# A change to a kernel

A Trainium2 kernel in raw Bass. Each change is traced through the code before it is run; then its result is given, and at the end why.

## The inputs

From the reference program:

~~~python
kernel_name = 'mk_conv_seq_d1_conv_nchw256_r4_f70084'
_drawn_inputs = setup_inputs
def setup_inputs(seed: int=0):
    np.random.seed(seed)
    _w = jnp.asarray
    def _rec_inputs():
        import jax
        import jax.numpy as jnp
        _gk = jax.random.key(seed)
        x = -0.0002091 + 1 * jax.random.normal(jax.random.fold_in(_gk, 1), (32, 64, 56, 56), jnp.float32)
        return x
    x = _rec_inputs()
    def _L0_conv_setup():
        import jax, jax.numpy as jnp
        import numpy as np
        EPS = 1e-05
        def _conv3x3(x, w, stride=1):
            return jax.lax.conv_general_dilated(x, w, window_strides=(stride, stride), padding=((1, 1), (1, 1)), dimension_numbers=('NCHW', 'OIHW', 'NCHW'))
        def _bn(x, gamma, beta, mean, var):
            inv = gamma * jax.lax.rsqrt(var + EPS)
            return x * inv[None, :, None, None] + (beta - mean * inv)[None, :, None, None]
        key = jax.random.key(seed)
        ks = jax.random.split(key, 11)
        N, C, H, W = (32, 64, 56, 56)
        x = jax.random.normal(ks[0], (N, C, H, W), dtype=jnp.float32)
        fan = C * 9
        w1 = jax.random.normal(ks[1], (C, C, 3, 3), dtype=jnp.float32) / np.sqrt(fan)
        w2 = jax.random.normal(ks[2], (C, C, 3, 3), dtype=jnp.float32) / np.sqrt(fan)
        g1 = jax.random.uniform(ks[3], (C,), dtype=jnp.float32, minval=0.5, maxval=1.5)
        b1 = jax.random.normal(ks[4], (C,), dtype=jnp.float32) * 0.1
        m1 = jax.random.normal(ks[5], (C,), dtype=jnp.float32) * 0.1
        v1 = jax.random.uniform(ks[6], (C,), dtype=jnp.float32, minval=0.5, maxval=1.5)
        g2 = jax.random.uniform(ks[7], (C,), dtype=jnp.float32, minval=0.5, maxval=1.5)
        b2 = jax.random.normal(ks[8], (C,), dtype=jnp.float32) * 0.1
        m2 = jax.random.normal(ks[9], (C,), dtype=jnp.float32) * 0.1
        v2 = jax.random.uniform(ks[10], (C,), dtype=jnp.float32, minval=0.5, maxval=1.5)
        return {'x': x, 'w1': w1, 'g1': g1, 'b1': b1, 'm1': m1, 'v1': v1, 'w2': w2, 'g2': g2, 'b2': b2, 'm2': m2, 'v2': v2}
    _L0_conv_all = _L0_conv_setup()
    _L0_conv_in = {k: v for k, v in _L0_conv_all.items() if k in ('w1', 'g1', 'b1', 'm1', 'v1', 'w2', 'g2', 'b2', 'm2', 'v2')}
    del _L0_conv_all
    return {'x': x, 'L0_conv_w1': _L0_conv_in['w1'], 'L0_conv_g1': _L0_conv_in['g1'], 'L0_conv_b1': _L0_conv_in['b1'], 'L0_conv_m1': _L0_conv_in['m1'], 'L0_conv_v1': _L0_conv_in['v1'], 'L0_conv_w2': _L0_conv_in['w2'], 'L0_conv_g2': _L0_conv_in['g2'], 'L0_conv_b2': _L0_conv_in['b2'], 'L0_conv_m2': _L0_conv_in['m2'], 'L0_conv_v2': _L0_conv_in['v2']}
def setup_inputs(seed=0):
    import zlib
    import numpy as np
    out = dict(_drawn_inputs(seed))
    spreads = {}
    factors = {}
    for name, (base, spread) in spreads.items():
        noise = np.random.default_rng([zlib.crc32(name.encode()), seed]).standard_normal(out[name].shape)
        drawn = base * np.exp(spread * noise) if base else spread * noise
        out[name] = jnp.asarray(drawn.astype(out[name].dtype))
    for name, factor in factors.items():
        out[name] = (out[name] * factor).astype(out[name].dtype)
    return out
~~~

## The kernel

This version passes the check below. Lines that stand in the diff are not repeated here, as marked.

~~~python
from contextlib import ExitStack
import concourse.bass as bass
from concourse import mybir
F32 = mybir.dt.float32
F32R = mybir.dt.float32r
ALU = mybir.AluOpType
ACT = mybir.ActivationFunctionType
EPS = 1e-5
# ... lines 9 to 16 stand in the diff
    H, W = ROWS, COLUMNS
    P = 2 * C
    NQ = H // 2
    NP = NQ + 1
    WQ = W // 2
    assert P == 128 and N % 4 == 0 and N > 8
    HALF1 = ((0, (NP + 1) // 2), ((NP + 1) // 2, NP))
    HALF2 = ((0, NQ // 2), (NQ // 2, NQ))
    MAXN = HALF1[0][1] * WQ
    HPLANE = NP * (WQ + 1) + 1
    XPLANE = NQ * (WQ + 1) + 1
    RUN = NQ * (WQ + 1)
    with ExitStack() as ctx:
        def sb(name, shape, dt=F32):
            return ctx.enter_context(nc.sbuf_tensor(name, shape, dt))
        def sem(name):
            return ctx.enter_context(nc.semaphore(name))
        x_sb = sb("x_sb", [P, XBUFS, 2 * (XPLANE + 1)])
        x_outer = sb("x_outer", [P, 2, RUN])
        x_inner = sb("x_inner", [P, TBUFS, 2, RUN])
        x_hi = sb("x_hi", [P, 2, 4, NQ, WQ], F32R)
        x_lo = sb("x_lo", [P, 2, 4, NQ, WQ], F32R)
        hidden = sb("hidden", [P, 2 * (HPLANE + 1)])
        t_inner = sb("t_inner", [P, 2, NP, WQ])
        t_outer = sb("t_outer", [P, 2, NP, WQ])
        ti_hi = sb("ti_hi", [P, 2, NP, WQ], F32R)
        ti_lo = sb("ti_lo", [P, 2, NP, WQ], F32R)
        h_hi = sb("h_hi", [P, 2, 2, NP, WQ], F32R)
        h_lo = sb("h_lo", [P, 2, 2, NP, WQ], F32R)
# ... lines 46 to 62 stand in the diff
        psum = ctx.enter_context(nc.psum_tensor("psum", [P, 2, 4, 512], F32))
# ... lines 64 to 83 stand in the diff
        xhi_ready = {"inner": sem("xhi_inner"), "outer": sem("xhi_outer")}
        xlo_ready = {"inner": sem("xlo_inner"), "outer": sem("xlo_outer")}
        th_ready, hhi_ready, hlo_ready = (
            {which: sem(f"{what}_{which}") for which in ("t1", "t2", "outer")} for what in ("th", "hhi", "hlo"))
        inner = {1: sem("inner1"), 2: sem("inner2")}
        z_ready = {1: sem("z1_ready"), 2: sem("z2_ready")}
        res_ready = sem("res_ready")
        joined = {1: sem("joined1"), 2: sem("joined2")}
        outer = {1: sem("outer1"), 2: sem("outer2")}
        hidden_ready = sem("hidden_ready")
        out_ready = sem("out_ready")
        stored = [sem("stored_a"), sem("stored_b")]
        x_rows = x.rearrange("n p c r -> n (p c) r")
        out_rows = out.rearrange("n p c s (h r) -> n (p c) h s r", h=2)
        hid_data = hidden[:, 0:2 * (HPLANE + 1)].rearrange("p (s r) -> p s r", s=2)[:, :, 0:NP * (WQ + 1)] \
            .rearrange("p s (r c) -> p s r c", c=WQ + 1)
        hid_cols = hidden[:, 0:2 * HPLANE].rearrange("p (s r) -> p s r", s=2)[:, :, 0:NP * (WQ + 1)] \
            .rearrange("p s (r c) -> p s r c", c=WQ + 1)
        def wait(eng, semaphore, value):
            if isinstance(value, int) and value <= 0:
# ... lines 104 to 110 stand in the diff
                    step(turn * 4 + (2 + k), (2 + k) % 4)
            for s in range(N - 6, N + 2):
                step(s, s % 4)
        def is_step(s, number):
# ... lines 115 to 123 stand in the diff
                done[0] += 1
                ins.then_inc(semaphore, 1)
# ... lines 126 to 168 stand in the diff
            full, places = (x_outer[:], slice(0, 2)) if which == "outer" else (x_inner[:, k], slice(2, 4))
            return full.rearrange("p s (j c) -> p s j c", c=WQ + 1)[:, :, :, 0:WQ], places
        def x_part(t, k, places):
            return t[:, k % 2, places]
        def until(n, k):
            return (n - k % 2) * 8 + 16
        def hidden_rows(half):
            return slice(0, NP) if half is None else slice(*HALF1[half])
        def hidden_parts(which, b, half=None):
            rows = hidden_rows(half)
            if which != "outer":
# ... lines 180 to 185 stand in the diff
            eng.dma_start(x_sb[:, k % XBUFS, :], x_rows[n]).then_inc(x_in[k % XBUFS], 16)
        block = ctx.enter_context(nc.Block())
        @block.sync
        def _(sp):
            def store(n, half):
                wait(sp, out_ready, 2 * n + half + 1)
# ... lines 192 to 203 stand in the diff
                    wait(sp, tx_ready["outer"], s + 3 - XBUFS)
                    load(sp, s + 2, k + 2)
                if there_is(s, s - 2):
                    store(s - 2, 0)
                    store(s - 2, 1)
                if not isinstance(s, int) or 0 <= s < N - 3:
                    wait(sp, res_ready, 2 * s)
                    load_even(s + 3, (k + 3) % 4)
            run(sp, step)
            for half in range(2):
# ... lines 214 to 261 stand in the diff
                cells = runs(x_sb[:, k % XBUFS], 0, XPLANE + 1).rearrange("p s (j c) -> p s j c", c=WQ + 1)
# ... lines 263 to 275 stand in the diff
            def join(conv, n, half, before):
                r0, r1 = (HALF1, HALF2)[conv - 1][half]
                width = (r1 - r0) * WQ
                dve.wait_ge(z_ready[conv], 2 * n + half + 1)
                dve.wait_ge(inner[conv], 2 * (2 * n + half) + 2)
                wait(dve, *((hidden_ready if before[0] == 1 else out_ready), 2 * before[1] + half + 1))
                t1 = psum[:, half, SUM_T1, 0:width].unsqueeze(1).broadcast_to((P, 2, width))
                nc.vector.tensor_tensor(psum[:, half, EVEN:ODD + 1, 0:width], t1, z[:, half, :, 0:width],
                                        ALU.add).then_inc(joined[conv], 1)
# ... lines 285 to 296 stand in the diff
                rows = hidden_rows(half)
                wait(dve, hlo_ready["outer"], n)
                nc.vector.tensor_tensor(t_outer[:, :, rows], hid_cols[:, :, rows, 0:WQ],
# ... lines 300 to 306 stand in the diff
                ka, kl = (k + 1) % 4, (k + 3) % 4
                if is_step(s, N):
                    sum_hidden(N - 1, 0)
                    difference_hidden(N - 1, 0)
                    outer_hidden(N - 1, 0)
                    split_hidden("t1", N - 1, kl % 2, 0)
                    split_hidden("t2", N - 1, kl % 2, 0)
                    sum_hidden(N - 1, 1)
                    difference_hidden(N - 1, 1)
                    join(2, N - 2, 1, before_conv2(N - 2))
                    split_hidden("outer", N - 1, kl % 2, 0)
                    outer_hidden(N - 1, 1)
                    split_hidden("t1", N - 1, kl % 2, 1)
                    split_hidden("t2", N - 1, kl % 2, 1)
                    join(2, N - 1, 0, before_conv2(N - 1))
                    split_hidden("outer", N - 1, kl % 2, 1)
                    return
                if last:
                    sum_hidden(s - 1)
                if there_is(s, s - 2):
# ... lines 327 to 337 stand in the diff
                if now:
                    join(1, s, 1, (2, s - 2))
                if ahead:
# ... lines 341 to 377 stand in the diff
            def residual(n, k, half):
                j0, j1 = HALF2[half]
                width = (j1 - j0) * WQ
                before = before_conv2(n)
                act.wait_ge(joined[before[0]], 2 * before[1] + half + 1)
                for i, bank, share in ((0, SUM_T1, 0.5), (1, SUM_T2, -0.5)):
                    ins = nc.scalar.activation(psum[:, half, bank, 0:width].rearrange("p (j q) -> p j q", q=WQ),
                                               x_full("inner", k)[0][:, i, j0:j1], ACT.Copy, scale=share)
                ins.then_inc(res_ready, 1)
            def high_hidden(which, n, b, half=None):
                full, hi, _ = hidden_parts(which, b, half)
                act.wait_ge(th_ready[which], n + 1 + (half or 0))
                wait(act, *((inner[2], 4 * n) if which != "outer" else (outer[2], 2 * (n - 1))))
                nc.scalar.activation(hi, full, ACT.Copy).then_inc(hhi_ready[which], 1)
            def copy_sum(conv, n, half):
                r0, r1 = (HALF1, HALF2)[conv - 1][half]
# ... lines 394 to 404 stand in the diff
                wait(act, th_ready["outer"], n)
                src = psum[:, half, EVEN:ODD + 1, 0:(k1 - k0) * WQ].rearrange("p s (r q) -> p s r q", q=WQ)
                if half == 0:
                    relu(slice(0, C), 0, src[:, :, 0, :])
                    relu(slice(0, P), slice(1, k1), src[:, :, 1:, :]).then_inc(hidden_ready, 1)
                else:
                    end = k1 - k0 - 1
                    relu(slice(C, P), NP - 1, src[:, :, end, :])
                    relu(slice(0, P), slice(k0, NP - 1), src[:, :, 0:end, :]).then_inc(hidden_ready, 1)
            def relu_out(n, half):
                j0, j1 = HALF2[half]
                act.wait_ge(outer[2], 2 * n + half + 1)
                wait(act, stored[half], 16 * n)
                nc.scalar.activation(out_sb[:, half], psum[:, half, EVEN:ODD + 1, 0:(j1 - j0) * WQ],
                                     ACT.Relu).then_inc(out_ready, 1)
            def step(s, k):
                ahead, now, last = there_is(s, s + 1), there_is(s, s), there_is(s, s - 1)
                ka, kl = (k + 1) % 4, (k + 3) % 4
                if is_step(s, N):
                    residual(N - 1, kl, 0)
                    high_hidden("t1", N - 1, kl % 2, 0)
                    high_hidden("t2", N - 1, kl % 2, 0)
                    relu_hidden(N - 1, 1)
                    high_hidden("outer", N - 1, kl % 2, 0)
                    relu_out(N - 2, 0)
                    copy_sum(2, N - 1, 0)
                    high_hidden("t1", N - 1, kl % 2, 1)
                    high_hidden("t2", N - 1, kl % 2, 1)
                    residual(N - 1, kl, 1)
                    high_hidden("outer", N - 1, kl % 2, 1)
                    relu_out(N - 2, 1)
# ... lines 436 to 457 stand in the diff
                if there_is(s, s - 2):
                    relu_out(s - 2, 1)
                if last:
                    high_hidden("outer", s - 1, kl % 2)
# ... lines 462 to 472 stand in the diff
                    high_x("outer", s + 1, ka)
                if last:
                    copy_sum(2, s - 1, 1)
            run(act, step)
        @block.tensor
        def _(pe):
            def sum_products(conv, half, i, bank, passes, onto):
                r0, r1 = (HALF1, HALF2)[conv - 1][half]
                width = (r1 - r0) * WQ
                whole = 1 - half if conv == 1 else 0
                todo = [(far, t, w) for far in (whole, 1 - whole) for t, w in passes]
                for at, (far, t, w) in enumerate(todo):
                    j0, j1 = r0 + far, r1 + far
                    skipped = 0
# ... lines 487 to 499 stand in the diff
                    hi, lo = x_hi[:, b, place], x_lo[:, b, place]
                elif i in (1, 2):
                    hi, lo = ti_hi[:, i - 1], ti_lo[:, i - 1]
                else:
# ... lines 504 to 518 stand in the diff
                for bank in (EVEN, ODD):
                    nc.tensor.matmul(psum[:, half, bank, 0:MAXN], hidden[:, 0:P], hidden[:, 0:MAXN],
                                     start=True, stop=True).then_inc(bits_set, 1)
# ... lines 522 to 528 stand in the diff
                    for half in range(2):
# ... lines 530 to 538 stand in the diff
                    if store:
# ... lines 540 to 554 stand in the diff
    import concourse.bacc as bacc
    from concourse.bass_utils import run_bass_kernel_spmd
    given = {name: np.asarray(a) for name, a in inputs.items()}
    batch, channels, height, width = given["x"].shape
    planes = np.transpose(given["x"].reshape(batch, channels, height // 2, 2, width // 2, 2), (0, 3, 1, 5, 2, 4))
    even = np.pad(planes[:, :, :, 0], ((0, 0),) * 4 + ((0, 1),)).reshape(batch, 2, channels, -1)
# ... lines 561 to 573 stand in the diff
    out = nc.dram_tensor("out_dram", (batch, 2, channels, 2, height * width // 4), F32, kind="ExternalOutput").ap()
    residual_block(nc, dram["x"], dram["w1"], dram["w2"], dram["params"], out)
    result = run_bass_kernel_spmd(nc, [{f"{name}_dram": a for name, a in arrays.items()}], core_ids=[0])
    found = result.results[0]["out_dram"].reshape(batch, 2, channels, 2, height // 2, width // 2)
    return np.ascontiguousarray(np.transpose(found, (0, 2, 4, 1, 5, 3))).reshape(batch, channels, height, width)
~~~

## The check

Each version is built for the chip and then run in the instruction-level simulator with its race detector on. The run must end, and the outputs must be finite and agree with the reference within bounds. A version can fail by a data race, a semaphore race, a deadlock, NaN or inf, wrong values, a read of memory that it has not written, or a refusal by the build. The simulator fills memory that was never written with NaN and refuses most reads of bytes that still belong to an earlier tile.

## Change 1, to the kernel above

~~~diff
--- before.py
+++ after.py
@@ -9,8 +9,10 @@
 XBUFS = 2
 ROWS, COLUMNS = 56, 56
 TBUFS = 4
+X_BLOCKS = ((0, 0, 1, 0), (0, 1, 0, 0), (0, 1, 1, 1), (1, 0, 0, 1), (1, 0, 1, 2), (1, 1, 0, 2))
+HID_BLOCKS = ((0, 0, 0, 1), (0, 0, 1, 0), (0, 1, 0, 0), (1, 0, 1, 2), (1, 1, 0, 2), (1, 1, 1, 1))
 OUTER = {1: {3: 0, 0: 1}, 2: {3: 0, 0: 1}}
-WARM_UP = 5
+WARM_UP = 2
 EVEN, ODD, SUM_T1, SUM_T2 = range(4)
 def residual_block(nc, x, w1, w2, params, out):
     N, _, C, _ = x.shape
@@ -46,17 +48,16 @@
         z = sb("z", [P, 2, 2, MAXN])
         out_sb = sb("out_sb", [P, 2, 2, (NQ // 2) * WQ])
         spare = {1: z[:].rearrange("p h s r -> p (h s r)"), 2: out_sb[:].rearrange("p h s r -> p (h s r)")}
-        def scratch(conv, at, kinds):
-            size = kinds * 3 * C
-            return spare[conv][:, at:at + size].rearrange("p (k h c) -> p k h c", k=kinds, h=3)
-        w_raw = {conv: scratch(conv, 0, 3) for conv in (1, 2)}
-        bn = sb("bn", [P, 8 + 4 * C])
-        var = sb("var", [P, 2 + 2 * C])
-        inv = sb("inv", [P, 2 + 2 * C])
-        tmp = sb("tmp", [P, 2 + 2 * C])
+        w_raw = {conv: spare[conv][:, 0:6 * P].rearrange("p (k f c) -> p k f c", k=3, f=2) for conv in (1, 2)}
+        w_sum = {conv: spare[conv][:, 6 * P:8 * P].rearrange("p (f c) -> p f c", f=2) for conv in (1, 2)}
+        COLS = 2 + C
+        bn = sb("bn", [P, 2 * COLS + 4])
+        gamma = bn[:, COLS:2 * COLS]
+        var = sb("var", [P, COLS])
+        inv = sb("inv", [P, COLS])
+        tmp = sb("tmp", [P, COLS])
+        half_inv = sb("half_inv", [P, COLS])
         bias = sb("bias", [P, 2])
-        g_t = {conv: scratch(conv, 9 * C, 4) for conv in (1, 2)}
-        g_sum = {conv: scratch(conv, 21 * C, 1)[:, 0] for conv in (1, 2)}
         wmat = {1: sb("w1_mat", [P, 4, 2, P]), 2: sb("w2_mat", [P, 4, 2, P])}
         w_hi = {1: sb("w1_hi", [P, 4, 2, P], F32R), 2: sb("w2_hi", [P, 4, 2, P], F32R)}
         w_lo = {1: sb("w1_lo", [P, 4, 2, P], F32R), 2: sb("w2_lo", [P, 4, 2, P], F32R)}
@@ -64,20 +65,19 @@
         x_in = [sem(f"x_in{i}") for i in range(XBUFS)]
         w_in = {1: sem("w1_in"), 2: sem("w2_in")}
         bn_in = sem("bn_in")
-        mat_zeroed = sem("mat_zeroed")
         zeroed = sem("zeroed")
         bits_set = sem("bits_set")
+        bn_step = sem("bn_step")
         var_ready = sem("var_ready")
         std_ready = sem("std_ready")
         inv_ready = sem("inv_ready")
-        bn_step = {1: sem("bn_step1"), 2: sem("bn_step2")}
-        scale_ready = {1: sem("scale1_ready"), 2: sem("scale2_ready")}
         bias_ready = sem("bias_ready")
+        w2_scaled = sem("w2_scaled")
         prep = {1: sem("prep1"), 2: sem("prep2")}
         outer_taps = {1: sem("outer_taps1"), 2: sem("outer_taps2")}
-        sets = ("inner1", "outer1", "all2")
-        mat_filled, mat_ready, whi_ready, wlo_ready = (
-            {which: sem(f"{what}_{which}") for which in sets} for what in ("filled", "mat", "whi", "wlo"))
+        whi_ready = {1: sem("whi1"), 2: sem("whi2")}
+        wlo_ready = {1: sem("wlo1"), 2: sem("wlo2")}
+        first_sum = sem("first_sum")
         even_in = [sem(f"even_in{i}") for i in range(TBUFS)]
         summed = [sem(f"summed{i}") for i in range(TBUFS)]
         tx_ready = {"inner": sem("tx_inner"), "outer": sem("tx_outer")}
@@ -104,7 +104,7 @@
                 return
             eng.wait_ge(semaphore, value)
         def run(eng, step):
-            for s in (-1, 0, 1):
+            for s in (0, 1):
                 step(s, s % 4)
             with eng.Fori(0, (N - 8) // 4) as turn:
                 for k in range(4):
@@ -115,9 +115,6 @@
             return isinstance(s, int) and s == number
         def there_is(s, image):
             return not isinstance(s, int) or 0 <= image < N
-        X_BLOCKS = ((0, 0, 1, 0), (0, 1, 0, 0), (0, 1, 1, 1), (1, 0, 0, 1), (1, 0, 1, 2), (1, 1, 0, 2))
-        HID_BLOCKS = ((0, 0, 0, 1), (0, 0, 1, 0), (0, 1, 0, 0), (1, 0, 1, 2), (1, 1, 0, 2), (1, 1, 1, 1))
-        FILTERS = {"inner1": (1, slice(1, 3)), "outer1": (1, slice(0, 4, 3)), "all2": (2, slice(0, 4))}
         def chain(eng, semaphore):
             done = [0]
             def after(ins):
@@ -126,43 +123,24 @@
                 eng.wait_ge(semaphore, done[0])
             return after
         def double_inner_filters(eng, conv, after):
-            w, g, total = w_raw[conv], g_t[conv], g_sum[conv]
-            after(eng.tensor_tensor(total[:], w[:, :, 0, :], w[:, :, 2, :], ALU.add))
-            eng.tensor_tensor(g[:, 1], total[:], w[:, :, 1, :], ALU.add)
-            after(eng.tensor_tensor(g[:, 2], total[:], w[:, :, 1, :], ALU.subtract))
+            w, mat, total = w_raw[conv], wmat[conv], w_sum[conv]
+            after(eng.tensor_tensor(total, w[:, 0], w[:, 2], ALU.add))
+            eng.tensor_tensor(mat[:, 2], total, w[:, 1], ALU.subtract).then_inc(prep[conv], 1)
+            eng.tensor_tensor(mat[:, 1], total, w[:, 1], ALU.add).then_inc(prep[conv], 1)
         def double_outer_filters(conv):
-            nc.scalar.wait_ge(w_in[conv], 16)
-            nc.scalar.activation(g_t[conv][:, 0], w_raw[conv][:, :, 0, :], ACT.Copy, scale=2.0)
-            nc.scalar.activation(g_t[conv][:, 3], w_raw[conv][:, :, 2, :], ACT.Copy,
+            nc.scalar.activation(wmat[conv][:, 0], w_raw[conv][:, 0], ACT.Copy, scale=2.0)
+            nc.scalar.activation(wmat[conv][:, 3], w_raw[conv][:, 2], ACT.Copy,
                                  scale=-2.0).then_inc(outer_taps[conv], 1)
-        def fill_matrix(copy, which, blocks):
-            conv, filters = FILTERS[which]
-            for far, ki, mo, kh in blocks:
-                half = slice(ki * C, ki * C + C)
-                ins = copy(wmat[conv][half, filters, far, mo * C:mo * C + C], g_t[conv][half, filters, kh, :])
-            ins.then_inc(mat_filled[which], 1)
-        def scale_matrix(eng, which):
-            conv, filters = FILTERS[which]
-            eng.wait_ge(mat_filled[which], 1)
-            eng.wait_ge(scale_ready[conv], 1)
-            part = wmat[conv][:, filters].rearrange("p i f (s c) -> p i (f s) c", c=C)
-            row = inv[:, 2 + (conv - 1) * C:2 + conv * C]
-            scale = row.unsqueeze(1).unsqueeze(1).broadcast_to((P, part.shape[1], 4, C))
-            eng.tensor_tensor(part, part, scale, ALU.mult).then_inc(mat_ready[which], 1)
-        def high_weights(which):
-            conv, part = FILTERS[which]
-            nc.scalar.wait_ge(mat_ready[which], 1)
-            nc.scalar.activation(w_hi[conv][:, part], wmat[conv][:, part], ACT.Copy).then_inc(whi_ready[which], 1)
-        def low_weights(eng, which):
-            conv, part = FILTERS[which]
-            eng.wait_ge(whi_ready[which], 1)
-            eng.tensor_tensor(w_lo[conv][:, part], wmat[conv][:, part], w_hi[conv][:, part].bitcast(F32),
-                              ALU.subtract).then_inc(wlo_ready[which], 1)
-        def newton_step(eng, after, part):
-            after(eng.tensor_tensor(tmp[:, part], inv[:, part], inv[:, part], ALU.mult))
-            after(eng.tensor_tensor(tmp[:, part], tmp[:, part], var[:, part], ALU.mult))
-            after(eng.tensor_scalar(tmp[:, part], tmp[:, part], -0.5, 1.5, ALU.mult, ALU.add))
-            after(eng.tensor_tensor(inv[:, part], inv[:, part], tmp[:, part], ALU.mult))
+        def high_weights(conv):
+            nc.scalar.wait_ge(prep[conv], 3)
+            nc.scalar.wait_ge(outer_taps[conv], 1)
+            nc.scalar.activation(w_hi[conv][:], wmat[conv][:], ACT.Copy).then_inc(whi_ready[conv], 1)
+        def low_weights(eng, conv):
+            eng.wait_ge(whi_ready[conv], 1)
+            eng.tensor_tensor(w_lo[conv][:], wmat[conv][:], w_hi[conv][:].bitcast(F32),
+                              ALU.subtract).then_inc(wlo_ready[conv], 1)
+        def landed(n, k):
+            return (n - k) * (16 // TBUFS) + (16 if k else 0)
         def runs(cells, first, step):
             return cells[:, first:first + 2 * step].rearrange("p (s r) -> p s r", s=2)[:, :, 0:RUN]
         def x_full(which, k):
@@ -180,6 +158,8 @@
                 i = ("t1", "t2").index(which)
                 return t_inner[:, i, rows], ti_hi[:, i, rows], ti_lo[:, i, rows]
             return t_outer[:, :, rows], h_hi[:, b, :, rows], h_lo[:, b, :, rows]
+        def splits(which, n):
+            return n + 1 if which == "outer" else n
         def before_conv2(n):
             return (2, n - 1) if isinstance(n, int) and n == N - 1 else (1, n + 1)
         def load(eng, n, k):
@@ -192,12 +172,11 @@
                 sp.dma_start(out_rows[n][:, half], out_sb[:, half]).then_inc(stored[half], 16)
             def load_even(n, k):
                 sp.dma_start(x_inner[:, k, 0], x_rows[n][:, 0:RUN]).then_inc(even_in[k], 16)
+            load(sp, 0, 0)
             sp.dma_start(bn[:], params).then_inc(bn_in, 16)
-            load(sp, 0, 0)
-            load_even(0, 0)
+            load_even(1, 1)
+            load(sp, 1, 1)
             sp.dma_start(w_raw[2], w2).then_inc(w_in[2], 16)
-            load(sp, 1, 1)
-            load_even(1, 1)
             load_even(2, 2)
             def step(s, k):
                 if not isinstance(s, int) or 0 <= s < N - 2:
@@ -214,48 +193,56 @@
                 sp.wait_ge(stored[half], 16 * N)
         @block.gpsimd
         def _(pool):
-            nc.gpsimd.memset(wmat[1][:], 0.0).then_inc(mat_zeroed, 1)
             nc.gpsimd.memset(hidden[:], 0.0).then_inc(zeroed, 1)
-            nc.gpsimd.memset(wmat[2][:], 0.0).then_inc(mat_zeroed, 1)
             def add_odd(n, k):
-                pool.wait_ge(even_in[k], (n - k) * (16 // TBUFS) + 16)
+                pool.wait_ge(even_in[k], landed(n, k))
                 odd = x_rows[n][:, XPLANE + 1:XPLANE + 1 + RUN]
                 pool.dma_start(x_inner[:, k, 0], odd, accum_op=ALU.add).then_inc(summed[k], 16)
-            add_odd(0, 0)
-            after, row = chain(pool, bn_step[2]), slice(2 + C, 2 + 2 * C)
-            pool.wait_ge(inv_ready, 2)
-            newton_step(pool, after, row)
-            after(pool.tensor_tensor(inv[:, row], inv[:, row], bn[:, 8 + C:8 + 2 * C], ALU.mult))
-            pool.tensor_scalar(inv[:, row], inv[:, row], 0.5, None, ALU.mult).then_inc(scale_ready[2], 1)
-            scale_matrix(pool, "inner1")
-            scale_matrix(pool, "outer1")
-            after = chain(pool, prep[2])
+            after = chain(pool, bn_step)
+            pool.wait_ge(std_ready, 1)
+            pool.wait_ge(inv_ready, 1)
+            after(pool.tensor_tensor(tmp[:], inv[:], inv[:], ALU.mult))
+            after(pool.tensor_tensor(tmp[:], tmp[:], var[:], ALU.mult))
+            after(pool.tensor_scalar(tmp[:], tmp[:], -0.5, 1.5, ALU.mult, ALU.add))
+            after(pool.tensor_tensor(inv[:], inv[:], tmp[:], ALU.mult))
+            after(pool.tensor_tensor(inv[:], inv[:], gamma, ALU.mult))
+            pool.tensor_scalar(half_inv[:], inv[:], 0.5, None, ALU.mult)
+            after(pool.tensor_tensor(bias[:], bn[:, 2 * COLS + 2:], inv[:, 0:2], ALU.mult))
+            pool.tensor_tensor(bias[:], bn[:, 2 * COLS:2 * COLS + 2], bias[:], ALU.subtract).then_inc(bias_ready, 1)
+            add_odd(1, 1)
             pool.wait_ge(w_in[2], 16)
-            double_inner_filters(pool, 2, after)
-            scale_matrix(pool, "all2")
+            pool.wait_ge(bn_step, 6)
+            part = w_raw[2].rearrange("p k f (s c) -> p (k f) s c", c=C)
+            scale = half_inv[:, 2:].unsqueeze(1).unsqueeze(1).broadcast_to((P, 6, 2, C))
+            pool.tensor_tensor(part, part, scale, ALU.mult).then_inc(w2_scaled, 1)
+            pool.wait_ge(w2_scaled, 1)
+            double_inner_filters(pool, 2, chain(pool, prep[2]))
             def step(s, k):
-                if is_step(s, 0):
-                    low_weights(pool, "all2")
                 if there_is(s, s + 2):
                     add_odd(s + 2, (k + 2) % 4)
             run(pool, step)
         @block.vector
         def _(dve):
+            dve.wait_ge(bn_in, 16)
+            nc.vector.tensor_scalar(var[:], bn[:, 0:COLS], EPS, None, ALU.add).then_inc(var_ready, 1)
             dve.wait_ge(w_in[1], 16)
             double_inner_filters(dve, 1, chain(dve, prep[1]))
-            dve.wait_ge(mat_zeroed, 1)
-            fill_matrix(nc.vector.tensor_copy, "inner1", X_BLOCKS)
-            after, part, row = chain(dve, bn_step[1]), slice(0, 2 + C), slice(2, 2 + C)
+            def first_x():
+                dve.wait_ge(x_in[0], 16)
+                cells = runs(x_sb[:, 0], 0, XPLANE + 1).rearrange("p s (j c) -> p s j c", c=WQ + 1)
+                planes = x_full("inner", 0)[0]
+                nc.vector.tensor_tensor(planes[:, 1], cells[:, 1, :, 0:WQ], cells[:, 0, :, 0:WQ],
+                                        ALU.subtract).then_inc(tx_ready["inner"], 1)
+                nc.vector.tensor_tensor(planes[:, 0], cells[:, 0, :, 0:WQ], cells[:, 1, :, 0:WQ],
+                                        ALU.add).then_inc(first_sum, 1)
+                cells = x_sb[:, 0, 0:2 * XPLANE].rearrange("p (s r) -> p s r", s=2)[:, :, 0:RUN] \
+                    .rearrange("p s (j c) -> p s j c", c=WQ + 1)
+                nc.vector.tensor_tensor(t_outer[:, :, 0:NQ], cells[:, :, :, 0:WQ], cells[:, :, :, 1:WQ + 1],
+                                        ALU.subtract).then_inc(tx_ready["outer"], 1)
             dve.wait_ge(std_ready, 1)
-            nc.vector.reciprocal(inv[:, part], inv[:, part]).then_inc(inv_ready, 1)
-            nc.vector.reciprocal(inv[:, 2 + C:], inv[:, 2 + C:]).then_inc(inv_ready, 1)
-            dve.wait_ge(inv_ready, 1)
-            newton_step(dve, after, part)
-            nc.vector.tensor_tensor(inv[:, 0:2], inv[:, 0:2], bn[:, 0:2], ALU.mult)
-            after(nc.vector.tensor_tensor(inv[:, row], inv[:, row], bn[:, 8:8 + C], ALU.mult))
-            nc.vector.tensor_scalar(inv[:, row], inv[:, row], 0.5, None, ALU.mult).then_inc(scale_ready[1], 1)
-            after(nc.vector.tensor_tensor(bias[:], bn[:, 6:8], inv[:, 0:2], ALU.mult))
-            nc.vector.tensor_tensor(bias[:], bn[:, 4:6], bias[:], ALU.subtract).then_inc(bias_ready, 1)
+            nc.vector.reciprocal(inv[:], inv[:]).then_inc(inv_ready, 1)
+            first_x()
+            low_weights(dve, 1)
             def difference_x(n, k):
                 dve.wait_ge(x_in[k % XBUFS], until(n, k))
                 wait(dve, res_ready, 2 * (n - TBUFS) + 2)
@@ -263,13 +250,13 @@
                 nc.vector.tensor_tensor(x_full("inner", k)[0][:, 1], cells[:, 1, :, 0:WQ], cells[:, 0, :, 0:WQ],
                                         ALU.subtract).then_inc(tx_ready["inner"], 1)
             def outer_x(n, k):
-                wait(dve, xlo_ready["outer"], n)
+                wait(dve, xlo_ready["outer"], n - 1)
                 cells = x_sb[:, k % XBUFS]
                 nc.vector.tensor_tensor(x_outer[:], runs(cells, 0, XPLANE), runs(cells, 1, XPLANE),
                                         ALU.subtract).then_inc(tx_ready["outer"], 1)
             def split_x(which, n, k):
                 full, places = x_full(which, k)
-                dve.wait_ge(xhi_ready[which], n + 1)
+                dve.wait_ge(xhi_ready[which], n)
                 nc.vector.tensor_tensor(x_part(x_lo, k, places), full,
                                         x_part(x_hi, k, places).bitcast(F32),
                                         ALU.subtract).then_inc(xlo_ready[which], 1)
@@ -285,12 +272,12 @@
             def sum_hidden(n, half=None):
                 rows = hidden_rows(half)
                 dve.wait_ge(hidden_ready, 2 * n + (2 if half is None else half + 1))
-                wait(dve, hlo_ready["t1"], n)
+                wait(dve, inner[2], 4 * n)
                 nc.vector.tensor_tensor(t_inner[:, 0, rows], hid_data[:, 0, rows, 0:WQ], hid_data[:, 1, rows, 0:WQ],
                                         ALU.add).then_inc(th_ready["t1"], 1)
             def difference_hidden(n, half=None):
                 rows = hidden_rows(half)
-                wait(dve, hlo_ready["t2"], n)
+                wait(dve, hlo_ready["t2"], n - 1)
                 nc.vector.tensor_tensor(t_inner[:, 1, rows], hid_data[:, 1, rows, 0:WQ], hid_data[:, 0, rows, 0:WQ],
                                         ALU.subtract).then_inc(th_ready["t2"], 1)
             def outer_hidden(n, half=None):
@@ -300,7 +287,7 @@
                                         hid_cols[:, :, rows, 1:WQ + 1], ALU.subtract).then_inc(th_ready["outer"], 1)
             def split_hidden(which, n, b, half=None):
                 full, hi, lo = hidden_parts(which, b, half)
-                dve.wait_ge(hhi_ready[which], n + 1 + (half or 0))
+                dve.wait_ge(hhi_ready[which], splits(which, n) + (half or 0))
                 nc.vector.tensor_tensor(lo, full, hi.bitcast(F32), ALU.subtract).then_inc(hlo_ready[which], 1)
             def step(s, k):
                 ahead, now, last = there_is(s, s + 1), there_is(s, s), there_is(s, s - 1)
@@ -327,11 +314,13 @@
                     join(2, s - 2, 1, before_conv2(s - 2))
                 if last:
                     difference_hidden(s - 1)
+                if last and not is_step(s, 1):
                     split_hidden("t1", s - 1, kl % 2)
                 if now:
                     join(1, s, 0, (2, s - 2))
-                if last:
+                if last and not is_step(s, 1):
                     split_hidden("t2", s - 1, kl % 2)
+                if last:
                     outer_hidden(s - 1)
                 if ahead:
                     difference_x(s + 1, ka)
@@ -341,37 +330,27 @@
                     outer_x(s + 1, ka)
                 if last:
                     split_hidden("outer", s - 1, kl % 2)
-                if is_step(s, -1):
-                    low_weights(dve, "inner1")
                 if ahead:
                     split_x("inner", s + 1, ka)
                 if last:
                     join(2, s - 1, 0, before_conv2(s - 1))
-                if is_step(s, -1):
-                    low_weights(dve, "outer1")
+                if is_step(s, 1):
+                    low_weights(dve, 2)
                 if ahead:
                     split_x("outer", s + 1, ka)
             run(dve, step)
         @block.scalar
         def _(act):
             act.dma_start(w_raw[1], w1).then_inc(w_in[1], 16)
-            act.wait_ge(bn_in, 16)
-            nc.scalar.activation(var[:, 0:2], bn[:, 2:4], ACT.Copy, bias=EPS)
-            nc.scalar.activation(var[:, 2:], bn[:, 8 + 2 * C:], ACT.Copy, bias=EPS).then_inc(var_ready, 1)
             act.wait_ge(var_ready, 1)
             nc.scalar.activation(inv[:], var[:], ACT.Sqrt).then_inc(std_ready, 1)
-            def copy(to, taps):
-                return nc.scalar.activation(to, taps, ACT.Copy)
+            act.wait_ge(w_in[1], 16)
             double_outer_filters(1)
-            act.wait_ge(outer_taps[1], 1)
-            act.wait_ge(mat_zeroed, 1)
-            fill_matrix(copy, "outer1", X_BLOCKS)
-            double_outer_filters(2)
-            high_weights("inner1")
+            high_weights(1)
             def high_x(which, n, k):
                 full, places = x_full(which, k)
                 if which == "inner":
-                    act.wait_ge(summed[k], (n - k) * (16 // TBUFS) + 16)
+                    act.wait_ge(summed[k], landed(n, k))
                 act.wait_ge(tx_ready[which], n + 1)
                 wait(act, outer[1], 2 * (n - 1))
                 nc.scalar.activation(x_part(x_hi, k, places), full, ACT.Copy).then_inc(xhi_ready[which], 1)
@@ -394,11 +373,17 @@
                 width = (r1 - r0) * WQ
                 act.wait_ge(inner[conv], 2 * (2 * n + half) + 1)
                 t2 = psum[:, half, SUM_T2, 0:width]
-                nc.scalar.activation(z[:, half, 0, 0:width], t2, ACT.Identity, bias=bias[:, conv - 1:conv])
-                nc.scalar.activation(z[:, half, 1, 0:width], t2, ACT.Identity, bias=bias[:, conv - 1:conv],
-                                     scale=-1.0).then_inc(z_ready[conv], 1)
+                if conv == 1:
+                    nc.scalar.activation(z[:, half, 0, 0:width], t2, ACT.Copy)
+                    ins = nc.scalar.activation(z[:, half, 1, 0:width], t2, ACT.Copy, scale=-1.0)
+                else:
+                    nc.scalar.activation(z[:, half, 0, 0:width], t2, ACT.Identity, bias=bias[:, 1:2])
+                    ins = nc.scalar.activation(z[:, half, 1, 0:width], t2, ACT.Identity, bias=bias[:, 1:2],
+                                               scale=-1.0)
+                ins.then_inc(z_ready[conv], 1)
             def relu(rows, pairs, sums):
-                return nc.scalar.activation(hid_data[rows, :, pairs, 0:WQ], sums[rows], ACT.Relu)
+                return nc.scalar.activation(hid_data[rows, :, pairs, 0:WQ], sums[rows], ACT.Relu,
+                                            bias=bias[rows, 0:1], scale=half_inv[rows, 0:1])
             def relu_hidden(n, half):
                 k0, k1 = HALF1[half]
                 act.wait_ge(outer[1], 2 * n + half + 1)
@@ -436,22 +421,19 @@
                     copy_sum(2, N - 1, 1)
                     return
                 if is_step(s, 0):
-                    act.wait_ge(prep[2], 2)
-                    act.wait_ge(outer_taps[2], 1)
-                    act.wait_ge(mat_zeroed, 2)
-                    fill_matrix(copy, "all2", HID_BLOCKS)
                     act.wait_ge(bias_ready, 1)
                     act.wait_ge(zeroed, 1)
                 if last:
                     relu_hidden(s - 1, 1)
                 if now:
                     copy_sum(1, s, 0)
-                if last:
+                if last and not is_step(s, 1):
                     high_hidden("t1", s - 1, kl % 2)
                 if there_is(s, s - 2):
                     relu_out(s - 2, 0)
-                if last:
+                if last and not is_step(s, 1):
                     high_hidden("t2", s - 1, kl % 2)
+                if last:
                     residual(s - 1, kl, 0)
                 if now:
                     copy_sum(1, s, 1)
@@ -462,11 +444,11 @@
                     copy_sum(2, s - 1, 0)
                     residual(s - 1, kl, 1)
                 if is_step(s, 0):
-                    high_weights("all2")
+                    act.wait_ge(w2_scaled, 1)
+                    double_outer_filters(2)
+                    high_weights(2)
                 if ahead:
                     high_x("inner", s + 1, ka)
-                if is_step(s, -1):
-                    high_weights("outer1")
                 if now:
                     relu_hidden(s, 0)
                 if ahead:
@@ -487,13 +469,18 @@
                     if conv == 1:
                         skipped = max(1 - j0, 0)
                         j0, j1 = max(j0, 1) - 1, min(j1, NQ + 1) - 1
-                    moving = t[:, j0:j1, :].rearrange("p r q -> p (r q)")
                     first = skipped * WQ
-                    ins = nc.tensor.matmul(psum[:, half, bank, first:first + (j1 - j0) * WQ],
-                                           w[:, i, far, :], moving,
+                    sums = psum[:, half, bank, first:first + (j1 - j0) * WQ].rearrange("p (r q) -> p r q", q=WQ)
+                    ins = nc.tensor.matmul(sums, w[:, i, far, :], t[:, j0:j1, 0:WQ],
                                            start=not onto and at == 0, stop=at == len(todo) - 1,
                                            skip_group_check=onto)
                 return ins
+            def whole_passes(conv, i):
+                if conv == 2:
+                    return ((t_inner[:, i - 1], wmat[2]),)
+                if i in (1, 2):
+                    return ((x_inner[:, 0, i - 1].rearrange("p (j c) -> p j c", c=WQ + 1), wmat[1]),)
+                return ((t_outer[:, OUTER[1][i]], wmat[1]),)
             def passes_of(conv, i, b):
                 if conv == 1:
                     place = (OUTER[1] | {1: 2, 2: 3})[i]
@@ -504,15 +491,23 @@
                     hi, lo = h_hi[:, b, OUTER[2][i]], h_lo[:, b, OUTER[2][i]]
                 return (hi, w_hi[conv]), (hi, w_lo[conv]), (lo, w_hi[conv])
             def inner_products_2(n, half, more=0):
-                pe.wait_ge(hlo_ready["t1"], n + 1 + more)
-                pe.wait_ge(hlo_ready["t2"], n + 1 + more)
+                first = is_step(n, 0)
+                if first:
+                    pe.wait_ge(th_ready["t1"], 1)
+                    pe.wait_ge(th_ready["t2"], 1)
+                else:
+                    pe.wait_ge(hlo_ready["t1"], n + more)
+                    pe.wait_ge(hlo_ready["t2"], n + more)
                 pe.wait_ge(res_ready, 2 * n + half + 1)
-                sum_products(2, half, 2, SUM_T2, passes_of(2, 2, 0), True).then_inc(inner[2], 1)
-                sum_products(2, half, 1, SUM_T1, passes_of(2, 1, 0), True).then_inc(inner[2], 1)
+                sum_products(2, half, 2, SUM_T2, whole_passes(2, 2) if first else passes_of(2, 2, 0),
+                             True).then_inc(inner[2], 1)
+                sum_products(2, half, 1, SUM_T1, whole_passes(2, 1) if first else passes_of(2, 1, 0),
+                             True).then_inc(inner[2], 1)
             def outer_products(conv, n, b, half):
                 pe.wait_ge(joined[conv], 2 * n + half + 1)
                 for i, bank in ((0, EVEN), (3, ODD)):
-                    ins = sum_products(conv, half, i, bank, passes_of(conv, i, b), True)
+                    passes = whole_passes(1, i) if conv == 1 and is_step(n, 0) else passes_of(conv, i, b)
+                    ins = sum_products(conv, half, i, bank, passes, True)
                 ins.then_inc(outer[conv], 1)
             pe.wait_ge(zeroed, 1)
             for half in range(2):
@@ -522,7 +517,6 @@
             for _ in range(WARM_UP):
                 nc.tensor.matmul(psum[:, 1, ODD, 0:MAXN], hidden[:, 0:P], hidden[:, 0:MAXN],
                                  start=True, stop=True).then_inc(bits_set, 1)
-            pe.wait_ge(wlo_ready["inner1"], 1)
             def step(s, k):
                 now, last, store = there_is(s, s), there_is(s, s - 1), there_is(s, s - 2)
                 if is_step(s, N):
@@ -530,9 +524,24 @@
                         outer_products(2, N - 2, k % 2, half)
                         inner_products_2(N - 1, half, half)
                     return
+                if is_step(s, 0):
+                    pe.wait_ge(prep[1], 2)
+                    pe.wait_ge(tx_ready["inner"], 1)
+                    for half in range(2):
+                        sum_products(1, half, 2, SUM_T2, whole_passes(1, 2), False).then_inc(inner[1], 1)
+                        if half == 0:
+                            pe.wait_ge(prep[1], 3)
+                            pe.wait_ge(first_sum, 1)
+                        sum_products(1, half, 1, SUM_T1, whole_passes(1, 1), False).then_inc(inner[1], 1)
+                    pe.wait_ge(outer_taps[1], 1)
+                    pe.wait_ge(tx_ready["outer"], 1)
+                    for half in range(2):
+                        outer_products(1, 0, 0, half)
+                    pe.wait_ge(wlo_ready[1], 1)
+                    return
                 for half in range(2):
                     if now:
-                        pe.wait_ge(xlo_ready["inner"], s + 1)
+                        pe.wait_ge(xlo_ready["inner"], s)
                         wait(pe, joined[2], 2 * (s - 2) + half + 1)
                         for i, bank in ((2, SUM_T2), (1, SUM_T1)):
                             sum_products(1, half, i, bank, passes_of(1, i, k % 2), False).then_inc(inner[1], 1)
@@ -540,15 +549,15 @@
                         pe.wait_ge(hlo_ready["outer"], s if is_step(s, N + 1) else s - 1)
                         outer_products(2, s - 2, k % 2, half)
                 if is_step(s, 1):
-                    pe.wait_ge(wlo_ready["all2"], 1)
+                    pe.wait_ge(prep[2], 3)
                 for half in range(2):
                     if last:
                         inner_products_2(s - 1, half)
-                    if is_step(s, 0):
-                        pe.wait_ge(wlo_ready["outer1"], 1)
                     if now:
-                        pe.wait_ge(xlo_ready["outer"], s + 1)
+                        pe.wait_ge(xlo_ready["outer"], s)
                         outer_products(1, s, k % 2, half)
+                if is_step(s, 1):
+                    pe.wait_ge(wlo_ready[2], 1)
             run(pe, step)
 def kernel(**inputs):
     import numpy as np
@@ -561,13 +570,19 @@
     odd = np.pad(planes[:, :, :, 1], ((0, 0),) * 4 + ((1, 0),)).reshape(batch, 2, channels, -1)
     between = ((0, 0),) * 3
     arrays = {"x": np.concatenate([np.pad(even, between + ((0, 1),)), np.pad(odd, between + ((0, 3),))], axis=3)}
-    for layer in (1, 2):
+    for layer, blocks in ((1, X_BLOCKS), (2, HID_BLOCKS)):
         w = np.transpose(given[f"L0_conv_w{layer}"], (1, 2, 3, 0))
-        arrays[f"w{layer}"] = np.ascontiguousarray(np.concatenate([w, w]))
-    columns = np.stack([given[f"L0_conv_{name}{layer}"] for name in "gvbm" for layer in (1, 2)], axis=1)
-    columns = np.concatenate([columns, columns])
-    row = np.concatenate([given[f"L0_conv_{name}{layer}"] for name in "gv" for layer in (1, 2)])
-    arrays["params"] = np.concatenate([columns, np.broadcast_to(row, (len(columns), len(row)))], axis=1)
+        placed = np.zeros((2, channels, 3, 2, 2, channels), w.dtype)
+        for far, ki, mo, kh in blocks:
+            placed[ki, :, :, far, mo, :] = w[:, kh]
+        arrays[f"w{layer}"] = placed.reshape(2 * channels, 3, 2, 2 * channels)
+    def columns(name):
+        two = np.stack([given[f"L0_conv_{name}{layer}"] for layer in (1, 2)], axis=1)
+        return np.concatenate([two, two])
+    def row(name):
+        return np.broadcast_to(given[f"L0_conv_{name}2"], (2 * channels, channels))
+    arrays["params"] = np.concatenate([columns("v"), row("v"), columns("g"), row("g"), columns("b"), columns("m")],
+                                      axis=1)
     nc = bacc.Bacc("TRN2", target_bir_lowering=False, num_devices=1)
     dram = {name: nc.dram_tensor(f"{name}_dram", a.shape, mybir.dt.from_np(a.dtype), kind="ExternalInput").ap()
              for name, a in arrays.items()}
~~~

### Trace

1. Hunks in order.
- Block tables become module-level; `WARM_UP` goes 5 to 2.
- `w_raw`, `w_sum` lie in `spare` (z, out_sb). `bn` is 2*66+4 = 136 columns; `var`, `inv`, `tmp`, `half_inv` are 66.
- Semaphores: `mat_zeroed`, `scale_ready`, `mat_*` go; `w2_scaled`, `first_sum` come.
- `run` starts at s=0.
- Filter helpers write `wmat` directly; `landed` and `splits` are new.
- SP no longer loads even(0); Pool does Newton, bias and w2 scaling; DVE gets `first_x`.
- Counts for xhi, xlo, and the t1/t2 counts of hhi, hlo shift by one. Image 0 skips the t1/t2 split.
- ACT applies BN1 in `relu`. PE uses F32 `whole_passes` for image 0.
- Host packs placed filters and new params.

2. Space. `spare[1]` has 2*2*420 = 1680 floats and `spare[2]` 4*392 = 1568; 8*P = 1024 fits. `bn` shrinks from 264 to 136 and the other small arrays shrink or are 66 wide. Nothing grows meaningfully.

3. Host data. Params are v(2)+row v(64), g(2)+row g(64), b(2), m(2), 136 in all. `bn[:, 2*COLS+2:]` is m and `2*COLS:2*COLS+2` is b, so bias = b - m*inv with inv already times gamma. `placed[ki, :, :, far, mo, :]` has shape (I, kw, O), equal to `w[:, kh]`. Its reshape (128,3,2,128) fits `w_raw`. Does a missing zero fill leave NaN in `wmat`? `np.zeros` supplies the empty blocks and all four filter slots are written over their full [2,128].

4. Filters. `chain` raises prep to 1 for the total; mat[:,2] makes 2 and mat[:,1] makes 3. PE waits 2 before using i=2 and 3 before i=1. The outer taps are 2*w0 and -2*w2 as before. Conv1 is unscaled, then `scale=half_inv[rows, 0:1]` with bias follows in `relu`; z without bias matches that, since (t1±t2) plus outer products is multiplied once. For conv2, `part` [P,6,2,64] is multiplied by `half_inv[:, 2:]`, per output channel, before doubling.

5. Pool BN chain. bn reaches Pool through var_ready, std_ready and inv_ready. Five `after` calls give 1..5, `half_inv` has no increment, bias multiply gives 6, so `wait_ge(bn_step, 6)` is reachable. Is `half_inv` finished by then? Each Q7 core takes instructions in order, and the Trainium skill's GPSIMD engine reference says an instruction completes when all eight cores are done; so completion of the bias multiply covers the earlier write on every core. ACT's read follows `bias_ready`, later still.

6. Scratch aliasing. z is first overwritten by `copy_sum(1,0,0)`. ACT ran `high_weights(1)` before it, with prep[1]≥3 and its own outer_taps. out_sb is first written by `relu_out(0,0)` at s=2, after `high_weights(2)` waited prep[2]≥3 at s=0. ACT reads `w_raw[2]` after `w2_scaled`, which follows w_in[2] and the in-place multiply. Both aliases are ordered.

7. `first_x`. Plane 1 is odd minus even and plane 0 is their sum, step XPLANE+1 = 814, matching the DMA offset. Outer is c minus c+1 with step 813; XPLANE*2 = 1626 fits in 1628, and it equals the old two `runs` for c<28. The pad column of x_inner slot 0 is never written; does anyone read it? `t[:, j0:j1, 0:WQ]` and `x_full` both stop at 28, so no NaN is read.

8. x counters. Image 0 makes both tx counts 1; image n waits n+1 in `high_x`. xhi and xlo count images 1..n, hence n. `outer_x` waits n-1: at n=1 none, at n=2 xlo outer 1. `landed(4,0)=16`, `landed(1,1)=16`, `landed(5,1)=32`, and slot 0's first load is image 4. SP's load of image 2 needs tx outer ≥1, the last x_sb[0] read in DVE order. `load_even(4,0)` at s=1 waits res_ready 2; residual(0,1) waits joined[1]≥4, which follows PE's reads of slot 0.

9. PE s=0. inner[1] goes 1 (T2 half 0), 2, 3, 4. `first_sum` precedes T1. Outer half 0 waits joined[1]=1; DVE's join needs z_ready 1 and inner[1] 2, both supplied without the outer. EVEN/ODD bits were set by the two start matmuls per half, so `onto` accumulates; conv1 T1/T2 start with the tap covering the whole half. Fewer warm-ups change no count, as nothing printed waits on `bits_set`. Moving size is at most 420 columns and both whole operands are F32. `t_outer` is read here and rewritten by `outer_hidden(0)`, after `sum_hidden(0)` waited hidden_ready 2, hence outer[1]=2.

10. s=0 elsewhere. ACT waits bias_ready, copies z twice, then w2_scaled and prep[2]; Pool depends only on early DVE/ACT work and DMAs. `high_x` image 1 needs tx inner 2 from `difference_x(1)`, whose res_ready wait is skipped. No cycle appears.

11. s=1. th t1/t2 reach 1, and PE reads full `t_inner` with wmat[2] after prep[2]≥3. hlo t1/t2 stay 0. `low_weights(dve, 2)` follows join(2,0,0), which waits hidden_ready 3, from relu_hidden(1,0), from outer[1]=3. Does PE's wlo[2] wait block that? It stands after both halves, so PE has already issued it.

12. `t_inner` reuse. `sum_hidden(1)` waits inner[2]≥4. `difference_hidden(1)` waits only hlo t2 ≥0, which is no wait: could it overwrite plane 1 while PE reads it? `sum_hidden(1)` stands earlier on DVE with `wait(dve, inner[2], 4 * n)`, and this closes it. At n=10 the waits are 40 and 9, with image 9's split being number 9. The inner[2] wait cannot hang: hidden_ready 2n+2 already needs outer products behind image n-1's inner products on PE.

13. Tail, N=32. hhi for image 31: 31 then 32; hlo the same; PE waits n+more = 31 and 32. sum_hidden(31,0) waits inner[2]≥124, complete by the PE step s=31 without DVE's step 32. `outer` counts keep n+1 because image 0 is split there. The run covers s=0,1, 2..25, 26..33.

14. Operand rules. Scale and bias are [P,1] SBUF pointers on ACT with partitions matching `rows`; Pool touches only SBUF; DVE's new ops read two SBUF inputs from partition 0. The three-dimensional matmul views are regular and of equal shape. Border rows of `hidden` stay zero since `relu` writes the same cells as before.

15. Weighing. No fault was found. The riskiest new access is PE's direct read of `t_inner` for image 0 against its rewriting for image 1, closed by `wait(dve, inner[2], 4 * n)` on the same DVE queue. Residual doubt lies in the builder's view of the mixed F32 passes and in same-engine ordering on Pool. The forecast is that the version passes.

Verdict before the run: it passes the check (chance of passing: 87 in 100).

### Result

The version passed the check.

## Why change 1 passed

A near version failed with a data race:

~~~text
RaceCondition: Single-core race (core 0)
READ(w2_lo) without proper synchronization with prior op WRITE(w2_lo) which is DVE instruction #26, but this READ is only synchronized with DVE instructions through #25.
Prior Instruction I-397 : DVE TensorTensor wait:S[whi2]>=1 out=[dt.float32r@w2_lo_set:[[1024, 128], [1, 1024]]] in=[dt.float32@w2_mat_set:[[1024, 128], [1, 1024]], dt.float32@w2_hi_set:[[1024, 128], [1, 1024]]] op=AluOpType.subtract  update:S[wlo2]++1
[cut]
~~~

From that version to this one:

~~~diff
--- before.py
+++ after.py
@@ -273,7 +273,5 @@
                 rows = hidden_rows(half)
                 dve.wait_ge(hidden_ready, 2 * n + (2 if half is None else half + 1))
-                if is_step(n, 1):
-                    dve.wait_ge(inner[2], 4)
-                wait(dve, hlo_ready["t1"], n - 1)
+                wait(dve, inner[2], 4 * n)
                 nc.vector.tensor_tensor(t_inner[:, 0, rows], hid_data[:, 0, rows, 0:WQ], hid_data[:, 1, rows, 0:WQ],
                                         ALU.add).then_inc(th_ready["t1"], 1)
@@ -553,6 +551,4 @@
                 if is_step(s, 1):
                     pe.wait_ge(prep[2], 3)
-                if is_step(s, 2):
-                    pe.wait_ge(wlo_ready[2], 1)
                 for half in range(2):
                     if last:
@@ -561,4 +557,6 @@
                         pe.wait_ge(xlo_ready["outer"], s)
                         outer_products(1, s, k % 2, half)
+                if is_step(s, 1):
+                    pe.wait_ge(wlo_ready[2], 1)
             run(pe, step)
 def kernel(**inputs):
~~~

The place most easily broken is PE's first read of `w2_lo`. PE does not use it for image 0's inner products, so the first read is `outer_products(2, 0, ...)` at s=2, inside the `Fori` loop. There s is `turn * 4 + (2 + k)`, not an int, and `is_step` returns `isinstance(s, int) and s == number`. The code's rule is that `is_step(s, 2)` is false while the instructions are being built.

The near version put `pe.wait_ge(wlo_ready[2], 1)` under that test, so the wait was never emitted. It also stood after `outer_products(2, s - 2, ...)`, too late for the first read.

The message reports a read of `w2_lo`, which in the printed code only PE's matmuls make, unordered after I-397, DVE #26, which waits on whi2 and increments wlo2. PE was ordered only through #25, likely `join(2, 0, 0)`. That call stands just before `low_weights(dve, 2)`, and PE's `pe.wait_ge(joined[conv], 2 * n + half + 1)` meets its increment.

The passing version tests `is_step(s, 1)`, an int from `for s in (0, 1)`. Its wait ends PE's step 1, ahead of every read of `w2_lo`. It cannot block the `join` before `low_weights`, since PE has by then issued both halves of `outer_products(1, 1, ...)`.

The trace in hindsight. The forecast was right, but its main reason missed the place the near version broke. Step 11 looked at the wlo2 wait only for deadlock ("Does PE's wlo[2] wait block that?") and never asked which read needs it, or whether the test is true inside `Fori`. Step 15 named `t_inner` as the riskiest access instead.

Step 7 is false in "The pad column of x_inner slot 0 is never written": `load_even(4, 0)` writes columns 0:RUN of plane 0, pad included. Only plane 1's pad stays unwritten, and the reads of plane 1 do stop at 28 columns.

The other counts recount correctly, among them 1..5 then 6 on `bn_step`, 124 for image 31, and s over 2..25 and 26..33. The result settles step 15's doubt about the builder and the F32 passes; it settles nothing about a chip.

To carry over. When a one-time wait stands under a Python test on the step number, check that this step is unrolled with an int, not run inside the device loop, and that the wait precedes the first read of the buffer it guards.
